# A change to a kernel

A Trainium2 kernel in raw Bass. Each change is traced through the code before it is run; then its result is given, and at the end why.

## The inputs

From the reference program:

~~~python
kernel_name = 'mk_sandwich_d2_jaxref_r4_2e6fb7'
~~~

The reference program's inputs, by name, type and shape:

~~~text
L0_attn_x: float32 [8, 1024, 256]
L0_attn_W_attn: float32 [256, 768]
L0_attn_b_attn: float32 [768]
L0_attn_W_proj: float32 [256, 256]
L0_attn_b_proj: float32 [256]
L0_ffn_w_router: float32 [256]
L0_ffn_W_qkv: float32 [768, 256]
L0_ffn_W_out: float32 [256, 256]
L0_ffn_g1: float32 [256]
L0_ffn_g2: float32 [256]
L0_ffn_W1: float32 [682, 256]
L0_ffn_W2: float32 [682, 256]
L0_ffn_W3: float32 [256, 682]
L1_attn_Wq: float32 [256, 256]
L1_attn_bq: float32 [256]
L1_attn_Wk: float32 [256, 256]
L1_attn_bk: float32 [256]
L1_attn_Wv: float32 [256, 256]
L1_attn_bv: float32 [256]
L1_attn_Wo: float32 [256, 256]
L1_attn_bo: float32 [256]
L1_attn_sample_idx: int32 [35]
L1_ffn_ln_gamma: float32 [256]
L1_ffn_ln_beta: float32 [256]
L1_ffn_fc1_q: int32 [256, 1024]
L1_ffn_fc1_scales: float32 [2, 1024]
L1_ffn_fc1_bias: float32 [1024]
L1_ffn_fc2_q: int32 [1024, 256]
L1_ffn_fc2_scales: float32 [8, 256]
L1_ffn_fc2_bias: float32 [256]
~~~

## The kernel

This version passes the check below. Parts that the changes do not touch are left out, as marked.

~~~python
import math
from contextlib import ExitStack
import numpy as np
import concourse.bass as bass
from concourse import mybir
F32 = mybir.dt.float32
BF16 = mybir.dt.bfloat16
I32 = mybir.dt.int32
U32 = mybir.dt.uint32
ALU = mybir.AluOpType
ACT = mybir.ActivationFunctionType
AX = mybir.AxisListType
P = 128
B, T, C = 8, 1024, 256
NT = T // P
# ... lines 16 to 25 left out
S = 35
# ... lines 27 to 32 left out
EPS_LN = 1e-5
# ... lines 34 to 47 left out
    def sb(self, name, shape, dt=F32):
        return self.stack.enter_context(self.nc.sbuf_tensor(name, shape, dt))
# ... lines 50 to 68 left out
def setup_attention(nc, io, w, ps):
    with Memory(nc) as m:
# ... lines 71 to 90 left out
        loads = [(wqkv_raw[:, :, :], io["L0_attn_W_attn"].rearrange("(k p) n -> p k n", p=P)),
# ... lines 92 to 97 left out
                 (w["router"][:, :], over_partitions(io["L0_ffn_w_router"]))]
        with nc.Block() as block:
            @block.sync
            def _(sp):
                with nc.allow_non_contiguous_dma(reason="a few columns of a bias"):
# ... lines 103 to 105 left out
            def _(g):
# ... lines 107 to 109 left out
                nc.gpsimd.memset(w["mhalf"][:, :], -0.5)
# ... lines 111 to 130 left out
            def _(v):
# ... lines 132 to 134 left out
                for src, dst, n in [(wqkv_raw[:, k, :], w["wqkv"][:, k, :], P) for k in range(KC)] \
                        + [(brow[:, :], brot[:, :], 1)]:
                    for qk in range(2):
                        a = src[:, qk * C:(qk + 1) * C].rearrange("p (n two) -> p n two", two=2)
                        o = dst[:, qk * C:(qk + 1) * C].rearrange("p (n two) -> p n two", two=2)
                        for into, x, y, op in ((0, 0, 1, ALU.subtract), (1, 1, 0, ALU.add)):
                            nc.vector.tensor_tensor(t0[0:n, :], a[:, :, x], ropec[0:n, :], ALU.mult)
                            nc.vector.tensor_tensor(t1[0:n, :], a[:, :, y], ropes[0:n, :], ALU.mult)
# ... lines 143 to 147 left out
                for k in range(KC):
                    nc.vector.tensor_copy(w["wqkv"][:, k, 2 * C:3 * C], wqkv_raw[:, k, 2 * C:3 * C])
                    nc.vector.tensor_scalar(bvrep[:, k, :], ones[:, :], bv[:, k:k + 1], None, ALU.mult)
# ... lines 151 to 156 left out
                nc.vector.tensor_tensor(w["bias_proj"][:, :], ps[:, 7, 0:C], bproj[:, :], ALU.add)
# ... lines 158 to 169 left out
def setup_rest_and_top_tokens(nc, io, w, ps):
    with Memory(nc) as m:
# ... lines 172 to 231 left out
        with nc.Block() as block:
            @block.sync
            def _(sp):
                with nc.allow_non_contiguous_dma(reason="a few columns of a bias"):
# ... lines 236 to 257 left out
            def _(v):
# ... lines 259 to 274 left out
                for n, (_, _, dst, _) in enumerate(quant):
                    v.wait_ge(unpacked, n + 1)
                    nc.vector.scalar_tensor_tensor(dst, dst, -128.0, scl[:, n % 2, :],
                                                   ALU.add, ALU.mult).then_inc(scaled, 1)
                nc.vector.drain()
                nc.vector.tensor_scalar(w["fc2"][:, :, :], w["fc2"][:, :, :], 0.5, None, ALU.mult)
                v.wait_ge(loaded, 16 * len(loads))
                nc.vector.tensor_scalar(w["fc2_b"][:, :], b2row[:, :], 0.5, None, ALU.mult)
# ... lines 283 to 304 left out
TABLES = {
    "ident": ([P, P], F32), "ident16": ([P, P], BF16), "mask_qk": ([P, P], BF16), "mask_kq": ([P, P], BF16),
    "zeros16": ([P, P], BF16), "zeros32": ([P, P], F32), "mask_f32": ([P, P], F32),
    "bdmask": ([P, HC, S1], F32), "mhalf": ([P, NT], F32),
# ... lines 309 to 311 left out
ATTENTION_WEIGHTS = {
    "wqkv": ([P, KC, 3 * C], F32), "bqk": ([P, 2 * KC], F32), "wproj": ([P, KC, C], F32),
    "bias_proj": ([P, C], F32), "router": ([P, C], F32),
# ... lines 315 to 341 left out
def steps_of_turn(tail, attention, head):
    if not attention:
        order = [("load_x",)] if head else []
        if tail:
# ... lines 346 to 349 left out
            order += [(kind, j) for kind in ("a_norm", "x1_stat", "xn1", "score") for j in range(NT)] + [("store",)]
        if head:
            order += [(kind, j) for kind in ("x_stat", "x_norm") for j in range(NT)] + [("xt", n, k) for n in range(NHALF) for k in range(KC)]
# ... lines 353 to 374 left out
    if head:
# ... lines 376 to 378 left out
        for t in range(4):
            put(13 + t, *[("x_norm", j) for j in tiles[2 * t:2 * t + 2]])
# ... lines 381 to 383 left out
        put(23, ("qk", 1, 0, 0), ("qk", 1, 0, 1))
        put(24, ("parts", 0, 0, 0))
        put(25, ("parts", 0, 0, 1), ("v", 0, 0))
        put(26, ("parts", 1, 0, 0), ("v", 0, 1))
        put(27, ("parts", 1, 0, 1))
        put(28, ("stack", 0))
    if tail:
        put(10, *[("a_norm", j) for j in tiles[0:2]])
        put(11, *[("a_norm", j) for j in tiles[2:8]])
        put(21, *[("x1_stat", j) for j in tiles[0:4]])
        put(22, *[("x1_stat", j) for j in tiles[4:6]])
        put(23, *[("x1_stat", j) for j in tiles[6:8]])
        put(33, *[("xn1", j) for j in tiles])
        put(34, *[("score", j) for j in tiles[0:4]])
        put(35, *[("score", j) for j in tiles[4:8]], ("store",))
    for s in range(SETS):
        if s + 1 < SETS or head:
            done = 0
            for g in range(9):
                upto = len(MU) * (g + 1) // 9
                put(s * n_eu + g, *[("max", s + 1, n) for n in range(done, upto)])
                done = upto
            put(s * n_eu + 9, ("rows", s + 1), ("nm", s + 1))
    order = []
    for t in range(SETS * n_eu + 1):
        rest = beside.get(t, [])
        cut = [rest[len(rest) * n // 3:len(rest) * (n + 1) // 3] for n in range(3)]
        if t < SETS * n_eu:
            for pair in range(2):
                order += [("exp", *divmod(t, n_eu), pair)] + cut[pair]
        if t:
            s, g = divmod(t - 1, n_eu)
            order.append(("av", s, g))
            if g == n_eu - 1 or EU[g + 1][0] != EU[g][0]:
                order.append(("y_out", s, EU[g][0]))
        order += cut[2]
    return order
def layer_stats(nc, stats, mv, tile, j):
    nc.vector.bn_stats(stats[:, j, :], tile)
    nc.vector.drain()
    return nc.vector.bn_aggr(mv[:, j, :], stats[:, j, :])
def rstd_of(nc, var, out, w, n, eps, ready, tmp, count):
# ... lines 426 to 437 stand in the diff
            "sq": m.sb("sq", [P, H, T], BF16),
            "sk": m.sb("sk", [P, H, T], BF16),
            "val": m.sb("val", [P, NT, H, 32]),
            "mx": m.sb("mx", [P, HS, NT, NHALF]),
            "nm": m.sb("nm", [P, HS, NT]),
            "nmr": m.sb("nmr", [HS * NT, P]),
            "nmp": m.sb("nmp", [HS * NT, PARTS, P], BF16),
            "pt": m.sb("pt", [P, 3, HS, BANK]),
            "yt": m.sb("yt", [P, SETS, T]),
            "rs": m.sb("rs", [P, 2, H]),
            "att": m.sb("att", [P, NT, C]),
# ... lines 449 to 456 stand in the diff
        e = {n: m.sem("a_" + n) for n in names}
        e["bank_filled"] = [m.sem(f"a_bank_filled{n}") for n in range(len(RING))]
        e["bank_taken"] = [m.sem(f"a_bank_taken{n}") for n in range(len(RING))]
        e["parts_out"] = [m.sem(f"a_parts_out{n}") for n in range(2 * KC)]
        e["stack_in"] = [m.sem(f"a_stack_in{n}") for n in range(KC)]
        e["nm_in"] = [m.sem(f"a_nm_in{s}") for s in range(SETS + 1)]
        with nc.Block() as block:
            @block.vector
            def _(v):
                nc.vector.memset(mem["val"][:, :, :, D:32], 0.0)
                nc.vector.memset(mem["sk"][ROWS:P, :, :], 1.0)
                nc.vector.memset(mem["mx"][:, :, :, :], -3e38)
                nc.vector.drain()
                nc.vector.memset(mem["val"][:, :, :, D:D + 1], 1.0)
        m.clear()
        attention_turn(nc, io, w, ps, mem, e, -1, tail=False, attention=False, head=True)
        m.clear()
        attention_turn(nc, io, w, ps, mem, e, 0, tail=False, attention=True, head=True)
        m.clear()
        with nc.Fori(1, B - 1) as b:
            attention_turn(nc, io, w, ps, mem, e, b, tail=True, attention=True, head=True)
            m.clear()
        attention_turn(nc, io, w, ps, mem, e, B - 1, tail=True, attention=True, head=False)
        m.clear()
        attention_turn(nc, io, w, ps, mem, e, B, tail=True, attention=False, head=False)
        m.clear()
def attention_turn(nc, io, w, ps, mem, e, b, tail, attention, head):
    order = steps_of_turn(tail, attention, head)
    numbers = {step: k for k, step in enumerate(s for s in order if s[0] in RING_STEPS)}
    filled, taken = e["bank_filled"], e["bank_taken"]
    n_eu = len(EU)
    x, xnt, qk, part, sq, sk, val = (mem[n] for n in ("x", "xnt", "qk", "part", "sq", "sk", "val"))
    mx, nm, nmr, nmp, pt, yt = (mem[n] for n in ("mx", "nm", "nmr", "nmp", "pt", "yt"))
    att, ynt, xr, sc = (mem[n] for n in ("att", "ynt", "xr", "sc"))
    R = HS * NT
    nth = {step: [s for s in order if s[0] == step[0]].index(step) for step in order}
    def bank_use(step):
        return numbers[step] % len(RING), numbers[step] // len(RING)
    def chunk_of(s):
        return s % SETS // SET_CHUNK
    with nc.Block() as block:
        @block.sync
        def _(sp):
            for step in order:
                kind, a = step[0], step[1:]
                if kind == "load_x":
                    sp.dma_start(x[:, :, :], io["x"][b + 1].rearrange("(j p) c -> p j c", p=P))\
                        .then_inc(e["x_in"], 16)
                elif kind == "load_xr":
                    sp.dma_start(xr[:, :, :], io["x"][b - 1].rearrange("(j p) c -> p j c", p=P))\
                        .then_inc(e["xr_in"], 16)
                elif kind == "parts":
                    r, chunk, n = a
                    if n == NHALF - 1:
                        sp.wait_ge(e["parts_ready"], nth[step] + 1)
                        sp.dma_start(io["parts"][2 * chunk + r].rearrange("a r t -> r a t"),
                                     part[:, r, :, :]).then_inc(e["parts_out"][2 * chunk + r], 16)
                elif kind == "stack":
                    chunk, = a
                    if attention and chunk == 0:
                        sp.wait_ge(e["exp_done"], 2 * n_eu * SET_CHUNK)
                    for r, dst, use in ((0, sq, Q_PARTS), (1, sk, K_PARTS)):
                        sp.wait_ge(e["parts_out"][2 * chunk + r], 16)
                        for c, p_ in enumerate(use):
                            sp.dma_start(dst[c * D:(c + 1) * D, chunk * HC:(chunk + 1) * HC, :],
                                         io["parts"][2 * chunk + r, p_].rearrange("(h d) t -> d h t", d=D))\
                                .then_inc(e["stack_in"][chunk], 16)
                elif kind == "nm":
                    s, = a
                    h0 = s % SETS * HS
                    sp.wait_ge(e["nmp_ready"], nth[step] + 1)
                    sp.dma_start(io["nm_parts"].rearrange("a r q -> r a q"), nmp[:, :, :]).then_inc(e["nm_out"], 16)
                    sp.wait_ge(e["nm_out"], 16 * (nth[step] + 1))
                    sp.dma_start(sq[ROWS:ROWS_M, h0:h0 + HS, :],
                                 io["nm_parts"].rearrange("a (h i) q -> a h (i q)", h=HS)).then_inc(e["nm_in"][s], 16)
                    sp.wait_ge(e["nm_in"][s], 16)
                elif kind == "store":
                    sp.wait_ge(e["x1_ready"], NT)
                    sp.dma_start(io["x1"][b - 1].rearrange("(j p) c -> p j c", p=P), xr[:, :, :])\
                        .then_inc(e["stored"], 16)
                    sp.wait_ge(e["xn1_ready"], NT)
                    sp.dma_start(io["xn1"][b - 1].rearrange("(j p) c -> p j c", p=P), att[:, :, :])\
                        .then_inc(e["stored"], 16)
            if tail:
                sp.wait_ge(e["stored"], 32)
        @block.gpsimd
        def _(g):
            for step in order:
# ... lines 545 to 556 stand in the diff
                        nc.gpsimd.tensor_tensor(xr[:, j, :], xr[:, j, :], att[:, j, :], ALU.add)\
# ... lines 558 to 565 stand in the diff
                kind, a = step[0], step[1:]
                if kind in RING_STEPS:
                    slot, uses = bank_use(step)
                if kind == "max":
                    s, n_unit = a
                    hh, i, half, n = MU[n_unit]
                    v.wait_ge(filled[slot], uses + 1)
                    nc.vector.reduce_max(mx[:, hh, i, half:half + 1], ps[:, RING[slot], 0:n], AX.X)\
                        .then_inc(taken[slot], 1)
                elif kind == "rows":
                    nc.vector.drain()
                    nc.vector.tensor_reduce(nm[:, :, :], mx[:, :, :, :], AX.X, ALU.max, negate=True)\
                        .then_inc(e["nm_ready"], 1)
                    v.wait_ge(filled[slot], uses + 1)
                    if nth[step]:
                        v.wait_ge(e["nm_out"], 16 * nth[step])
                    nc.vector.tensor_copy(nmr[:, :], ps[0:R, RING[slot], 0:P]).then_inc(taken[slot], 1)
                    nc.vector.drain()
                    nc.vector.tensor_copy(nmp[:, 0, :], nmr[:, :])
                    nc.vector.drain()
                    nc.vector.tensor_tensor(nmr[:, :], nmr[:, :], nmp[:, 0, :], ALU.subtract)
                    nc.vector.drain()
                    nc.vector.tensor_copy(nmp[:, 1, :], nmr[:, :])
                    nc.vector.drain()
                    nc.vector.tensor_tensor(nmp[:, 2, :], nmr[:, :], nmp[:, 1, :], ALU.subtract)\
                        .then_inc(e["nmp_ready"], 1)
                elif kind == "parts":
                    r, chunk, n = a
                    half = slice(n * BANK, (n + 1) * BANK)
                    slot, uses = bank_use(("qk", r, chunk, n))
                    v.wait_ge(taken[slot], uses + 1)
                    if nth[step] >= 2 * NHALF:
                        v.wait_ge(e["parts_out"][2 * (1 - chunk) + r], 16)
                    nc.vector.tensor_copy(part[:, r, 0, half], qk[:, r, half])
                    nc.vector.drain()
                    nc.vector.tensor_tensor(qk[:, r, half], qk[:, r, half], part[:, r, 0, half], ALU.subtract)
                    nc.vector.drain()
                    nc.vector.tensor_copy(part[:, r, 1, half], qk[:, r, half])
                    nc.vector.drain()
                    nc.vector.tensor_tensor(part[:, r, 2, half], qk[:, r, half], part[:, r, 1, half], ALU.subtract)\
                        .then_inc(e["parts_ready"], 1)
                elif kind == "x_stat":
                    j, = a
                    v.wait_ge(e["x_in"], 16)
# ... lines 610 to 621 stand in the diff
                    yq = ps[:, RING[slot], :].rearrange("p (h d) -> p h d", d=32)
                    nc.vector.reciprocal(mem["rs"][:, i % 2, :], yq[:, :, D])
                    nc.vector.drain()
                    nc.vector.tensor_tensor(att[:, i, :].rearrange("p (h d) -> p h d", d=D), yq[:, :, 0:D],
                                            spread(mem["rs"][:, i % 2, :], 2, D), ALU.mult)\
                        .then_inc(taken[slot], 1)
                elif kind == "proj":
                    i, = a
                    v.wait_ge(filled[slot], uses + 1)
                    nc.vector.tensor_tensor(att[:, i, :], ps[:, RING[slot], 0:C], w["bias_proj"][:, :], ALU.add)\
                        .then_inc(taken[slot], 1)
                    nc.vector.drain()
# ... lines 634 to 661 stand in the diff
                        nc.vector.tensor_copy(w["scores"][:, bass.ds(b - 1, 1), :], spread(sc[:, :], 1, 1))
        @block.tensor
        def _(pe):
            for step in order:
                kind, a = step[0], step[1:]
                if kind in RING_STEPS:
                    slot, uses = bank_use(step)
                    bank = RING[slot]
                    if uses:
                        pe.wait_ge(taken[slot], uses)
                if kind == "max":
                    s, n_unit = a
                    hh, i, half, n = MU[n_unit]
                    h = s % SETS * HS + hh
                    if n_unit == 0 and (s == SETS or s == SET_CHUNK):
                        pe.wait_ge(e["stack_in"][chunk_of(s)], 16 * 2 * len(Q_PARTS))
                    diag = (i * P) // BANK == half
                    last = nc.tensor.matmul(ps[:, bank, 0:n], sq[0:ROWS, h, i * P:(i + 1) * P],
                                            sk[0:ROWS, h, half * BANK:half * BANK + n], start=True, stop=not diag)
                    if diag:
                        last = nc.tensor.matmul(ps[:, bank, n - P:n], w["ident16"][:, :], w["mask_qk"][:, :],
                                                start=False, stop=True)
                    last.then_inc(filled[slot], 1)
                elif kind == "rows":
                    pe.wait_ge(e["nm_ready"], nth[step] + 1)
                    nc.tensor.transpose(ps[0:R, bank, 0:P], nm[:, :, :].rearrange("p h i -> p (h i)"),
                                        w["ident"][:, :]).then_inc(filled[slot], 1)
                elif kind == "exp":
                    s, g, pair = a
                    half, j, q0, n = EU[g]
                    if g == 0 and s:
                        pe.wait_ge(e["nm_in"][s], 16)
                    t = 2 * (s * n_eu + g) + pair
                    if t >= 2:
                        pe.wait_ge(e["exp_done"], t - 1)
                    for f in range(2):
                        h = s * HS + 2 * pair + f
                        bank = 2 + 2 * (t % 2) + f
                        diag = q0 == j * P
                        last = nc.tensor.matmul(ps[:, bank, 0:n], sk[0:ROWS_M, h, j * P:(j + 1) * P],
                                                sq[0:ROWS_M, h, q0:q0 + n], start=True, stop=not diag)
                        if diag:
# ... lines 704 to 722 left out
                elif kind == "xt":
                    n, k = a
                    pe.wait_ge(e["x_ready"], 4 * (n + 1))
# ... lines 726 to 752 left out
                elif kind == "t1":
                    i, = a
                    for s in range(SETS):
                        last = nc.tensor.transpose(ps[:, bank, s * P:(s + 1) * P],
                                                   yt[:, s, i * P:(i + 1) * P], w["ident"][:, :])
                    last.then_inc(filled[slot], 1)
                elif kind == "t2":
                    i, = a
                    slot1, uses1 = bank_use(("t1", i))
                    pe.wait_ge(taken[slot1], uses1 + 1)
                    for k in range(KC):
                        last = nc.tensor.transpose(ps[:, bank, k * P:(k + 1) * P],
                                                   att[:, i, k * P:(k + 1) * P], w["ident"][:, :])
                    last.then_inc(filled[slot], 1)
                elif kind == "proj":
                    i, = a
                    slot2, uses2 = bank_use(("t2", i))
                    pe.wait_ge(taken[slot2], uses2 + 1)
                    for k in range(KC):
                        last = nc.tensor.matmul(ps[:, bank, 0:C], ynt[:, i % 2, k, :], w["wproj"][:, k, :],
                                                start=(k == 0), stop=(k == KC - 1))
                    last.then_inc(filled[slot], 1)
        @block.scalar
        def _(act):
            for step in order:
                kind, a = step[0], step[1:]
                if kind in RING_STEPS:
                    slot, uses = bank_use(step)
                if kind == "exp":
                    s, g, pair = a
                    half, j, q0, n = EU[g]
                    u = s * n_eu + g
                    t = 2 * u + pair
                    act.wait_ge(e["s_full"], t + 1)
                    if u >= 3:
                        act.wait_ge(e["av_done"], u - 2)
                    bank = 2 + 2 * (t % 2)
                    nc.scalar.activation(pt[:, u % 3, 2 * pair:2 * pair + 2, 0:n], ps[:, bank:bank + 2, 0:n],
                                         ACT.Exp, scale=SCALE).then_inc(e["exp_done"], 1)
                elif kind == "y_out":
                    s, half = a
                    act.wait_ge(e["av_done"], s * n_eu + sum(1 for u in EU if u[0] <= half))
                    if tail and s == 0:
# ... lines 796 to 801 stand in the diff
                    nc.scalar.copy(xnt[:, k, n * BANK:(n + 1) * BANK], ps[:, RING[slot], :])\
                        .then_inc(taken[slot], 1)
                elif kind == "qk":
                    r, chunk, n = a
                    act.wait_ge(filled[slot], uses + 1)
                    if nth[step] >= 2 * NHALF:
                        act.wait_ge(e["parts_ready"], nth[step] - 2 * NHALF + 1)
                    nc.scalar.activation(qk[:, r, n * BANK:(n + 1) * BANK], ps[:, RING[slot], :], ACT.Identity,
                                         bias=w["bqk"][:, r * KC + chunk:r * KC + chunk + 1])\
                        .then_inc(taken[slot], 1)
                elif kind == "v":
                    chunk, n = a
                    act.wait_ge(filled[slot], uses + 1)
                    if attention and chunk == 0:
                        act.wait_ge(e["av_done"], SET_CHUNK * n_eu)
                    nc.scalar.copy(val[:, 4 * n:4 * n + 4, chunk * HC:(chunk + 1) * HC, 0:D],
                                   ps[:, RING[slot], :].rearrange("p (j h d) -> p j h d", j=4, d=D))\
                        .then_inc(taken[slot], 1)
                elif kind == "t2":
                    i, = a
                    act.wait_ge(filled[slot], uses + 1)
                    if i >= 2:
                        slot2, uses2 = bank_use(("proj", i - 2))
                        act.wait_ge(filled[slot2], uses2 + 1)
                    nc.scalar.copy(ynt[:, i % 2, :, :],
                                   ps[:, RING[slot], 0:C].rearrange("p (k t) -> p k t", k=KC))\
                        .then_inc(taken[slot], 1)
SLOTS = 4
PAIR_STEPS = ("xs", "hnt", "q_t", "k_t", "val", "s", "pt", "o", "ot", "xa", "hnt2", "gate", "up", "ff",
              "put", "xt", "xst", "ks", "q", "qt", "ms")
def mod_steps(pick, block_out, post):
    tiles = range(NT)
    of_pick = {"oh", "xs", "hn", "hnt", "k_t", "q_t", "val", "s", "less", "exp", "sum"}
    of_block = {"keep_xs", "pt", "o", "ot", "xa", "hn2", "hnt2", "gate", "up", "ff"}
    order = [("keep_xs",), ("pt", 0), ("oht",)] + [("oh", j) for j in tiles]
    order += [("pt", 1), ("put", 0), ("o",), ("put", 1), ("ot",), ("xs",)] + [("a_norm", j) for j in tiles]
    order += [("hn",), ("xa",), ("hnt",), ("hn2",), ("k_t",), ("q_t",), ("val",), ("hnt2",)]
    order += [("x2_stat", j) for j in tiles] + [("gate",), ("up",), ("s", 0)] + [("xn2", j) for j in tiles]
    order += [("xt", 0), ("s", 1), ("xt", 1), ("ff",), ("xst",), ("q", 0), ("less",), ("ks",), ("q", 1)]
    order += [("qt", 0), ("qt", 1), ("exp",)] + [("ms", j) for j in tiles] + [("sum",), ("measure",)]
    return [step for step in order if (pick if step[0] in of_pick else block_out if step[0] in of_block else post)]
def mod_loop(nc, io, w, ps):
    with Memory(nc) as m:
        mem = {
# ... lines 846 to 853 left out
            "junk": m.sb("cjunk", [P, C]),
# ... lines 855 to 860 left out
            "vtmp": m.sb("cvtmp", [P, NT]), "rstd": m.sb("crstd", [P, NT]),
# ... lines 862 to 865 left out
        names = """first_in next_in oh_ready oht_ready xs_ss rms_step rms_ready xs_kept hn_ready
            less_ready exp_done xa_ss rms2_step rms2_ready hn2_ready silu_ready delta_ready a_stat a_rstd a_norm x2_ready
# ... lines 868 to 872 left out
        with nc.Block() as block:
            @block.sync
            def _(sp):
                sp.dma_start(mem["idxb"][:, :], over_partitions(io["top_tokens"][0, :])).then_inc(e["first_in"], 16)
                sp.dma_start(mem["xm"][:, :, :], io["xn1"][0].rearrange("(j p) c -> p j c", p=P))\
# ... lines 878 to 880 left out
        mod_turn(nc, io, w, ps, mem, e, 0, pick=True, block_out=False, post=False, next_pick=True, next_post=False)
        m.clear()
        mod_turn(nc, io, w, ps, mem, e, 1, pick=True, block_out=True, post=False, next_pick=True, next_post=True)
# ... lines 884 to 889 left out
        mod_turn(nc, io, w, ps, mem, e, B, pick=False, block_out=True, post=True, next_pick=False, next_post=True)
# ... lines 891 to 894 left out
def mod_turn(nc, io, w, ps, mem, e, b, pick, block_out, post, next_pick, next_post):
# ... lines 896 to 898 left out
    (xm, idxb, oh, xs, hn, hnt, qt, kbd, val, sm, smx, ssum, ss, stmp, srs, junk, xs1, pt, o, ot, xa, hn2, hnt2, gate,
     delta, x, xn, idxc, oht, stats, mv, vtmp, rstd, xnt, xst, ks, ksbd, q, qtt, mm) = (mem[n] for n in """xm idxb oh xs
        hn hnt qt kbd val sm smx ssum ss stmp srs junk xs1 pt o ot xa hn2 hnt2 gate delta x xn idxc oht stats mv vtmp
        rstd xnt xst ks ksbd q qtt mm""".split())
# ... lines 903 to 915 left out
    with nc.Block() as block:
        @block.sync
        def _(sp):
            if next_pick:
                until_filled(sp, "xs")
                sp.dma_start(idxb[:, :], over_partitions(io["top_tokens"][b + 1, :])).then_inc(e["next_in"], 16)
                sp.dma_start(xm[:, :, :], rows("xn1", b + 1)).then_inc(e["next_in"], 16)
# ... lines 923 to 929 left out
            if next_post:
# ... lines 931 to 936 left out
                sp.dma_start(xn[:, :, :], rows("xn1", b - 1)).then_inc(e["next_in"], 16)
# ... lines 938 to 947 left out
        def _(g):
            for step in order:
# ... lines 950 to 952 left out
                elif kind == "hn":
                    g.wait_ge(e["xs_ss"], 1)
                    nc.gpsimd.tensor_scalar(stmp[:, 0:1], ss[:, 0:1], 1.0 / C, EPS_RMS, ALU.mult, ALU.add)\
                        .then_inc(e["rms_step"], 1)
                    g.wait_ge(e["rms_step"], 1)
                    nc.gpsimd.tensor_tensor(srs[:, 0:1], stmp[:, 0:1], w["mhalf"][:, 0:1], ALU.pow)\
                        .then_inc(e["rms_ready"], 1)
                elif kind == "hn2":
                    g.wait_ge(e["xa_ss"], 1)
                    nc.gpsimd.tensor_scalar(stmp[:, 1:2], ss[:, 1:2], 1.0 / C, EPS_RMS, ALU.mult, ALU.add)\
                        .then_inc(e["rms2_step"], 1)
                    g.wait_ge(e["rms2_step"], 1)
                    nc.gpsimd.tensor_tensor(srs[:, 1:2], stmp[:, 1:2], w["mhalf"][:, 0:1], ALU.pow)\
                        .then_inc(e["rms2_ready"], 1)
                elif kind == "a_norm" and a[0] == 0:
                    g.wait_ge(e["a_stat"], 1)
                    rstd_of(nc, mv[:, :, 1], rstd[:, :], w, NT, EPS_LN, e["pool_step"], vtmp[:, :], 1)\
                        .then_inc(e["a_rstd"], 1)
                elif kind == "x2_stat":
                    j, = a
                    g.wait_ge(e["a_norm"], j + 1)
                    nc.gpsimd.tensor_tensor(x[:, j, :], x[:, j, :], xn[:, j, :], ALU.add)\
                        .then_inc(e["x2_ready"], 1)
                elif kind == "xn2" and a[0] == 0:
                    g.wait_ge(e["x2_stat"], 1)
                    rstd_of(nc, mv[:, :, 1], rstd[:, :], w, NT, EPS_LN, e["pool_step"], vtmp[:, :], 2)\
                        .then_inc(e["x2_rstd"], 1)
        @block.vector
        def _(v):
            for step in order:
# ... lines 983 to 991 left out
                elif kind == "xs":
# ... lines 993 to 997 left out
                    nc.vector.scalar_tensor_tensor(junk[:, :], xs[:, :], 1.0, xs[:, :], ALU.mult, ALU.mult,
                                                   accum_out=ss[:, 0:1]).then_inc(e["xs_ss"], 1)
                elif kind == "hn":
                    v.wait_ge(e["rms_ready"], 1)
                    nc.vector.scalar_tensor_tensor(hn[:, :], xs[:, :], srs[:, 0:1], w["g1"][:, :],
                                                   ALU.mult, ALU.mult).then_inc(e["hn_ready"], 1)
                elif kind == "k_t":
                    v.wait_ge(filled[slot], uses + 1)
                    for k in range(KC):
                        last = nc.vector.tensor_tensor(kbd[:, k, :, :], spread(one[:, k * P:(k + 1) * P], 1, HC),
                                                       w["bdmask"][:, :, 0:1].to_broadcast([P, HC, P]), ALU.mult)
                    last.then_inc(taken[slot], 1)
                elif kind == "s":
# ... lines 1011 to 1014 left out
                    nc.vector.scalar_tensor_tensor(sm[:, HC * n:HC * (n + 1), :],
                                                   both.rearrange("p two (h k) -> p (two h) k", k=P), SCALE,
                                                   spread(w["mask_f32"][:, :], 1, HC), ALU.mult, ALU.add)\
# ... lines 1018 to 1029 left out
                elif kind == "o":
                    v.wait_ge(filled[slot], uses + 1)
                    nc.vector.tensor_tensor(o[:, :, :], one[:, 0:C].rearrange("p (h d) -> p h d", d=D),
                                            spread(ssum[:, :], 2, D), ALU.mult).then_inc(taken[slot], 1)
                elif kind == "xa":
                    v.wait_ge(filled[slot], uses + 1)
                    v.wait_ge(e["xs_kept"], 1)
                    nc.vector.tensor_tensor(xa[:, :], one[:, 0:C], xs1[:, :], ALU.add).then_inc(taken[slot], 1)
                    nc.vector.drain()
                    nc.vector.scalar_tensor_tensor(junk[:, :], xa[:, :], 1.0, xa[:, :], ALU.mult, ALU.mult,
                                                   accum_out=ss[:, 1:2]).then_inc(e["xa_ss"], 1)
                elif kind == "hn2":
                    v.wait_ge(e["rms2_ready"], 1)
                    nc.vector.scalar_tensor_tensor(hn2[:, :], xa[:, :], srs[:, 1:2], w["g2"][:, :],
                                                   ALU.mult, ALU.mult).then_inc(e["hn2_ready"], 1)
                elif kind == "up":
                    v.wait_ge(filled[slot], uses + 1)
                    until_taken(v, "gate")
                    nc.vector.tensor_tensor(gate[:, :, :],
                                            both.rearrange("p two (f t) -> p (two f) t", t=P)[:, 0:FT, :],
                                            gate[:, :, :], ALU.mult).then_inc(taken[slot], 1)
                elif kind == "ff":
# ... lines 1052 to 1054 left out
                    nc.vector.tensor_tensor(delta[:, :], one[:, 0:C], xa[:, :], ALU.add).then_inc(taken[slot], 1)
                    nc.vector.drain()
                    nc.vector.tensor_tensor(delta[:, :], delta[:, :], xs1[:, :], ALU.subtract)\
# ... lines 1058 to 1061 left out
                elif kind == "put":
# ... lines 1063 to 1065 left out
                    nc.vector.tensor_tensor(xn[:, tiles, :].rearrange("p j c -> p (j c)"),
                                            xn[:, tiles, :].rearrange("p j c -> p (j c)"),
                                            both.rearrange("p two n -> p (two n)"), ALU.add).then_inc(taken[slot], 1)
# ... lines 1069 to 1076 left out
                elif kind == "a_norm":
                    j, = a
                    v.wait_ge(e["a_rstd"], 1)
                    nc.vector.tensor_scalar(xn[:, j, :], xn[:, j, :], mv[:, j, 0:1], rstd[:, j:j + 1],
                                            ALU.subtract, ALU.mult).then_inc(e["a_norm"], 1)
# ... lines 1082 to 1087 left out
                elif kind == "xn2":
                    j, = a
                    v.wait_ge(e["x2_rstd"], 1)
                    nc.vector.tensor_scalar(xn[:, j, :], x[:, j, :], mv[:, j, 0:1], rstd[:, j:j + 1],
                                            ALU.subtract, ALU.mult).then_inc(e["xn2_ready"], 1)
# ... lines 1093 to 1096 left out
                elif kind == "ks":
                    v.wait_ge(filled[slot], uses + 1)
                    for k in range(KC):
                        last = nc.vector.tensor_scalar(ks[:, k, 0:S], one[:, k * S:(k + 1) * S],
                                                       w["ps_bk"][:, k:k + 1], None, ALU.add)
# ... lines 1102 to 1105 left out
                    nc.vector.tensor_scalar(ks[:, :, S:S1], ks[:, :, S:S1], 1.0 / S, None, ALU.mult)
                    nc.vector.drain()
                    for k in range(KC):
                        nc.vector.tensor_tensor(ksbd[:, k, :, :], spread(ks[:, k, :], 1, HC), w["bdmask"][:, :, :],
                                                ALU.mult).then_inc(e["ksbd_ready"], 1)
                elif kind == "q":
                    n, = a
                    v.wait_ge(filled[slot], uses + 1)
                    nc.vector.tensor_tensor(q[:, 4 * n:4 * n + 4, :],
                                            both.rearrange("p two (j c) -> p (two j) c", c=C),
                                            spread(w["ps_bq"][:, :], 1, 4), ALU.add).then_inc(taken[slot], 1)
                elif kind == "ms":
# ... lines 1118 to 1122 left out
                    nc.vector.tensor_tensor(mm[:, j, :, :], mm[:, j, :, :], of_heads[:, :, :, S],
                                            ALU.subtract).then_inc(taken[slot], 1)
# ... lines 1125 to 1256 left out
        def _(act):
            chunks = {"hnt": hnt, "q_t": qt, "ot": ot, "hnt2": hnt2}
            for step in order:
# ... lines 1260 to 1273 left out
                elif kind == "exp":
                    act.wait_ge(e["less_ready"], 1)
                    for h in range(H):
                        last = nc.scalar.activation(sm[:, h, :], sm[:, h, :], ACT.Exp, bias=smx[:, h:h + 1],
# ... lines 1278 to 1292 left out
def top_queries(nc, io, w, ps):
    with Memory(nc) as m:
        full = m.sem("d_full")
        ready = m.sem("d_ready")
# ... lines 1297 to 1301 left out
        with nc.Block() as block:
# ... lines 1303 to 1308 left out
            def _(v):
# ... lines 1310 to 1322 left out
                nc.vector.tensor_copy(idxf[:, :], idx[:, :]).then_inc(ready, 1)
            @block.sync
            def _(sp):
                sp.wait_ge(ready, 1)
# ... lines 1327 to 1332 left out
def prob_steps(attention, forward):
# ... lines 1334 to 1343 left out
    norms = [(kind, j) for kind in ("a_norm", "x3_stat", "hh", "hh_stat", "hn") for j in tiles]
# ... lines 1345 to 1348 left out
    after = [("r_norm", j) for j in tiles]
# ... lines 1350 to 1364 left out
def prob_loop(nc, io, w, ps):
    with Memory(nc) as m:
        oh = m.sb("eoh", [P, NT, HU])
        mem = {
# ... lines 1369 to 1380 left out
            "stats": m.sb("estats", [P, NT, 6]), "rstd": m.sb("erstd", [P, NT]), "vtmp": m.sb("evtmp", [P, NT]),
            "mv": m.sb("emv", [P, NT, 2]), "fmv": m.sb("efmv", [P, NT, 2]), "fstats": m.sb("efstats", [P, NT, 6]),
            "att": m.sb("eatt", [P, NT, C]), "x": m.sb("ex", [P, NT, C]), "hh": m.sb("ehh", [P, NT, C]),
            "ht": m.sb("eht", [P, KC, T]), "yb": m.sb("eyb", [P, F2T, BANK]),
        }
        names = """x_in next_in first_in oh_ready oht_ready xnt_full xnt_ready qb_full qbd_ready kt_full kt_ready
            v_full v_ready s_full nb_ready exp_ready pn_ready pt_full pt_ready_a pt_ready_v vm_full vmr_ready ot_full
            obd_ready g_full g_ready base_full base_ready ctx_full ctx_ready a_rstd a_norm x3_ready x3_stat
# ... lines 1389 to 1408 left out
        prob_turn(nc, io, w, ps, mem, e, 0, attention=True, forward=False, following=True)
# ... lines 1410 to 1415 left out
        prob_turn(nc, io, w, ps, mem, e, B, attention=False, forward=True, following=False)
        m.clear()
def prob_turn(nc, io, w, ps, mem, e, b, attention, forward, following):
    order = prob_steps(attention, forward)
    (xn, q, idxb, idxc, oh, pt, oht, xnt, kt, vv, qbd, obd, nmx, nb, sums, pr, vm, vmr, mean1, gg, base, stats,
     rstd, mv, fmv, fstats, att, x, hh, ht, yb) = (mem[n] for n in """xn q idxb idxc oh pt oht xnt kt vv qbd obd nmx nb
        sums pr vm vmr mean1 gg base stats rstd mv fmv fstats att x hh ht yb""".split())
    with nc.Block() as block:
# ... lines 1424 to 1449 left out
        def _(g):
            if not forward:
                return
            def rstd_step(var, n, done):
                rstd_of(nc, var, rstd[:, :], w, NT, EPS_LN, e["pool_step"], mem["vtmp"][:, :], n)\
                    .then_inc(e[done], 1)
            rstd_step(mv[:, :, 1], 1, "a_rstd")
            g.wait_ge(e["x_in"], 16)
            for j in range(NT):
                g.wait_ge(e["a_norm"], j + 1)
                nc.gpsimd.tensor_tensor(x[:, j, :], x[:, j, :], att[:, j, :], ALU.add).then_inc(e["x3_ready"], 1)
# ... lines 1461 to 1464 left out
            for j in range(NT):
                g.wait_ge(e["hn_ready"], j + 1)
                nc.gpsimd.tensor_tensor(hh[:, j, :], hh[:, j, :], w["fc2_b"][:, :], ALU.add)\
# ... lines 1468 to 1470 left out
            for j in range(NT):
                g.wait_ge(e["r_norm"], j + 1)
                nc.gpsimd.tensor_tensor(x[:, j, :], x[:, j, :], hh[:, j, :], ALU.add).then_inc(e["out_ready"], 1)
        @block.vector
        def _(v):
            def normalise(dst, src, moments, j, ready):
                nc.vector.tensor_scalar(dst[:, j, :], src[:, j, :], moments[:, j, 0:1], rstd[:, j:j + 1],
                                        ALU.subtract, ALU.mult).then_inc(e[ready], 1)
            for step in order:
# ... lines 1480 to 1488 left out
                elif kind == "qtop":
                    k, = a
                    v.wait_ge(e["qb_full"], k + 1)
                    nc.vector.tensor_tensor(qbd[:, k, k * HALF:(k + 1) * HALF].rearrange("p (h u) -> p h u", u=S),
                                            ps[:, 4 + k, 0:HALF].rearrange("p (h u) -> p h u", u=S),
                                            w["bdmask"][:, :, 0:S], ALU.mult).then_inc(e["qbd_ready"], 1)
                elif kind == "v":
                    j, = a
                    v.wait_ge(e["v_full"], j + 1)
                    nc.vector.tensor_tensor(vv[:, j, :], ps[:, 4 + j % 2, 0:C], w["ps_bv"][:, :],
                                            ALU.add).then_inc(e["v_ready"], 1)
                elif kind == "s":
# ... lines 1501 to 1505 left out
                    nc.vector.tensor_scalar(nb[:, mt:mt + 1], nmx[:, mt:mt + 1], SCALE, None,
                                            ALU.mult).then_inc(e["nb_ready"], 1)
# ... lines 1508 to 1514 left out
                elif kind == "pt":
# ... lines 1516 to 1519 left out
                    nc.vector.tensor_scalar(pr[:, mt % 3, :], pr[:, mt % 3, :], sums[:, mt:mt + 1], None,
                                            ALU.mult).then_inc(e["pn_ready"], 1)
# ... lines 1522 to 1525 left out
                elif kind == "base":
                    v.wait_ge(e["base_full"], 1)
                    nc.vector.tensor_tensor(base[:, :], ps[:, 2, 0:C], w["ps_bo"][:, :], ALU.add)\
                        .then_inc(e["base_ready"], 1)
                elif kind == "ot":
                    k, = a
                    v.wait_ge(e["ot_full"], k + 1)
                    nc.vector.scalar_tensor_tensor(
                        obd[:, k, k * HALF:(k + 1) * HALF].rearrange("p (h u) -> p h u", u=S),
                        ps[:, k, 0:HALF].rearrange("p (h u) -> p h u", u=S), vm[:, k:k + 1],
                        w["bdmask"][:, :, 0:S], ALU.subtract, ALU.mult).then_inc(e["obd_ready"], 1)
                elif kind == "ctx":
# ... lines 1538 to 1541 left out
                    nc.vector.tensor_tensor(att[:, j, :], ps[:, 2 + j % 2, 0:C], base[:, :],
                                            ALU.add).then_inc(e["ctx_ready"], 1)
                    nc.vector.drain()
                    layer_stats(nc, stats, mv, att[:, j, :], j)
                elif kind == "a_norm":
                    v.wait_ge(e["a_rstd"], 1)
                    normalise(att, att, mv, a[0], "a_norm")
# ... lines 1549 to 1564 left out
                elif kind == "hn":
                    v.wait_ge(e["hh_rstd"], 1)
                    normalise(att, hh, fmv, a[0], "hn_ready")
                elif kind == "f2":
# ... lines 1569 to 1571 left out
                    nc.vector.tensor_tensor(hh[:, j, :], ps[:, 6 + j % 2, 0:C], hh[:, j, :],
                                            ALU.add).then_inc(e["r_ready"], 1)
# ... lines 1574 to 1581 left out
        def _(pe):
# ... lines 1583 to 1587 left out
            for step in order:
# ... lines 1589 to 1687 left out
                elif kind == "ht":
# ... lines 1689 to 1692 left out
                    turned(att, 6 + k % 2, n, k, "ht_full")
# ... lines 1694 to 1716 left out
        def _(act):
            for step in order:
# ... lines 1719 to 1723 left out
                elif kind == "kt":
# ... lines 1725 to 1727 left out
                    nc.scalar.activation(kt[:, cc, n * BANK:(n + 1) * BANK], ps[:, u % 2, :], ACT.Identity,
                                         bias=w["ps_bk"][:, cc:cc + 1]).then_inc(e["kt_ready"], 1)
                elif kind == "s":
# ... lines 1731 to 1735 left out
                    nc.scalar.activation(pr[:, mt % 3, :].rearrange("p (n t) -> p n t", n=NHALF),
                                         ps[0:MR, b0:b0 + 2, :], ACT.Exp, bias=nb[:, mt:mt + 1], scale=SCALE,
# ... lines 1738 to 1747 left out
                elif kind == "ht":
                    n, k = a
                    act.wait_ge(e["ht_full"], KC * n + k + 1)
                    nc.scalar.activation(ht[:, k, n * BANK:(n + 1) * BANK], ps[:, 6 + k % 2, :], ACT.Identity,
                                         scale=w["gamma"][:, k:k + 1],
                                         bias=w["beta"][:, k:k + 1]).then_inc(e["ht_ready"], 1)
                elif kind == "f1":
# ... lines 1755 to 1758 left out
                    nc.scalar.activation(yb[:, f, :], ps[:, 6 + f % 2, :], ACT.Silu,
                                         bias=w["fc1_b"][:, f:f + 1]).then_inc(e["y_ready"], 1)
# ... lines 1761 to 1780 left out
_SCRATCH = {"parts": ((2 * KC, PARTS, P, T), BF16), "nm_parts": ((PARTS, HS * NT, P), BF16),
            "x1": ((B, T, C), F32), "xn1": ((B, T, C), F32),
# ... lines 1783 to 1802 left out
~~~

## The check

Each version is built for the chip and then run in the instruction-level simulator with its race detector on. The run must end, and the outputs must be finite and agree with the reference within bounds. A version can fail by a data race, a semaphore race, a deadlock, NaN or inf, wrong values, a read of memory that it has not written, or a refusal by the build. The simulator fills memory that was never written with NaN and refuses most reads of bytes that still belong to an earlier tile.

## Change 1, to the kernel above

~~~diff
--- before.py
+++ after.py
@@ -426,12 +426,19 @@
     nc.gpsimd.tensor_scalar(tmp, var, eps, None, ALU.add).then_inc(ready, 1)
     nc.gpsimd.wait_ge(ready, count)
     return nc.gpsimd.tensor_tensor(out, tmp, w["mhalf"][:, 0:n], ALU.pow)
+def rstd_and_shift(nc, moments, rstd, shift, w, tmp, ready, count):
+    nc.gpsimd.tensor_scalar(tmp, moments[:, :, 1], EPS_LN, None, ALU.add).then_inc(ready, 1)
+    nc.gpsimd.tensor_scalar(shift, moments[:, :, 0], -1.0, None, ALU.mult).then_inc(ready, 1)
+    nc.gpsimd.wait_ge(ready, count + 2)
+    nc.gpsimd.tensor_tensor(rstd, tmp, w["mhalf"][:, 0:NT], ALU.pow).then_inc(ready, 1)
+    nc.gpsimd.wait_ge(ready, count + 3)
+    return nc.gpsimd.tensor_tensor(shift, shift, rstd, ALU.mult)
 def attention_loop(nc, io, w, ps):
     with Memory(nc) as m:
         mem = {
             "x": m.sb("x", [P, NT, C]),
             "hstats": m.sb("hstats", [P, NT, 6]), "hmv": m.sb("hmv", [P, NT, 2]),
-            "hrstd": m.sb("hrstd", [P, NT]), "htmp": m.sb("htmp", [P, NT]),
+            "hrstd": m.sb("hrstd", [P, NT]), "htmp": m.sb("htmp", [P, NT]), "hshift": m.sb("hshift", [P, NT]),
             "xnt": m.sb("xnt", [P, KC, T]),
             "qk": m.sb("qk", [P, 2, T]),
             "part": m.sb("part", [P, 2, PARTS, T], BF16),
@@ -449,8 +456,8 @@
             "ynt": m.sb("ynt", [P, 2, KC, P]),
             "xr": m.sb("xr", [P, NT, C]),
             "tstats": m.sb("tstats", [P, NT, 6]), "tmv": m.sb("tmv", [P, NT, 2]),
-            "trstd": m.sb("trstd", [P, NT]), "ttmp": m.sb("ttmp", [P, NT]),
-            "sc": m.sb("sc", [P, NT]), "junk": m.sb("junk", [P, 2, C], BF16),
+            "trstd": m.sb("trstd", [P, NT]), "ttmp": m.sb("ttmp", [P, NT]), "tshift": m.sb("tshift", [P, NT]),
+            "sc": m.sb("sc", [P, NT]), "junk": m.sb("junk", [P, NT, C], BF16),
         }
         names = """x_in x_stat head_step x_rstd x_ready
             parts_ready nm_ready nmp_ready nm_out s_full exp_done av_done yt_ready xr_in a_stat tail_step a_rstd a_norm x1_ready x1_stat x1_rstd xn1_ready stored""".split()
@@ -545,12 +552,12 @@
                 kind = step[0]
                 if kind == "x_norm" and step[1] == 0:
                     g.wait_ge(e["x_stat"], 1)
-                    rstd_of(nc, mem["hmv"][:, :, 1], mem["hrstd"][:, :], w, NT, EPS_LN, e["head_step"],
-                            mem["htmp"][:, :], 1).then_inc(e["x_rstd"], 1)
+                    rstd_and_shift(nc, mem["hmv"], mem["hrstd"][:, :], mem["hshift"][:, :], w, mem["htmp"][:, :],
+                                   e["head_step"], 0).then_inc(e["x_rstd"], 1)
                 elif kind == "a_norm" and step[1] == 0:
                     g.wait_ge(e["a_stat"], 1)
-                    rstd_of(nc, mem["tmv"][:, :, 1], mem["trstd"][:, :], w, NT, EPS_LN, e["tail_step"],
-                            mem["ttmp"][:, :], 1).then_inc(e["a_rstd"], 1)
+                    rstd_and_shift(nc, mem["tmv"], mem["trstd"][:, :], mem["tshift"][:, :], w, mem["ttmp"][:, :],
+                                   e["tail_step"], 0).then_inc(e["a_rstd"], 1)
                     g.wait_ge(e["xr_in"], 16)
                     for j in range(NT):
                         g.wait_ge(e["a_norm"], j + 1)
@@ -558,8 +565,8 @@
                             .then_inc(e["x1_ready"], 1)
                 elif kind == "xn1" and step[1] == 0:
                     g.wait_ge(e["x1_stat"], 1)
-                    rstd_of(nc, mem["tmv"][:, :, 1], mem["trstd"][:, :], w, NT, EPS_LN, e["tail_step"],
-                            mem["ttmp"][:, :], 2).then_inc(e["x1_rstd"], 1)
+                    rstd_and_shift(nc, mem["tmv"], mem["trstd"][:, :], mem["tshift"][:, :], w, mem["ttmp"][:, :],
+                                   e["tail_step"], 3).then_inc(e["x1_rstd"], 1)
         @block.vector
         def _(v):
             for step in order:
@@ -610,12 +617,6 @@
                     last = layer_stats(nc, mem["hstats"], mem["hmv"], x[:, j, :], j)
                     if j == NT - 1:
                         last.then_inc(e["x_stat"], 1)
-                elif kind == "x_norm":
-                    j, = a
-                    v.wait_ge(e["x_rstd"], 1)
-                    nc.vector.tensor_scalar(x[:, j, :], x[:, j, :], mem["hmv"][:, j, 0:1],
-                                            mem["hrstd"][:, j:j + 1], ALU.subtract, ALU.mult)\
-                        .then_inc(e["x_ready"], 1)
                 elif kind == "t1":
                     i, = a
                     v.wait_ge(filled[slot], uses + 1)
@@ -634,28 +635,16 @@
                     last = layer_stats(nc, mem["tstats"], mem["tmv"], att[:, i, :], i)
                     if i == NT - 1:
                         last.then_inc(e["a_stat"], 1)
-                elif kind == "a_norm":
-                    j, = a
-                    v.wait_ge(e["a_rstd"], 1)
-                    nc.vector.tensor_scalar(att[:, j, :], att[:, j, :], mem["tmv"][:, j, 0:1],
-                                            mem["trstd"][:, j:j + 1], ALU.subtract, ALU.mult)\
-                        .then_inc(e["a_norm"], 1)
                 elif kind == "x1_stat":
                     j, = a
                     v.wait_ge(e["x1_ready"], j + 1)
                     last = layer_stats(nc, mem["tstats"], mem["tmv"], xr[:, j, :], j)
                     if j == NT - 1:
                         last.then_inc(e["x1_stat"], 1)
-                elif kind == "xn1":
-                    j, = a
-                    v.wait_ge(e["x1_rstd"], 1)
-                    nc.vector.tensor_scalar(att[:, j, :], xr[:, j, :], mem["tmv"][:, j, 0:1],
-                                            mem["trstd"][:, j:j + 1], ALU.subtract, ALU.mult)\
-                        .then_inc(e["xn1_ready"], 1)
                 elif kind == "score":
                     j, = a
-                    nc.vector.drain()
-                    nc.vector.scalar_tensor_tensor(mem["junk"][:, j % 2, :], att[:, j, :], 1.0, w["router"][:, :],
+                    v.wait_ge(e["xn1_ready"], j + 1)
+                    nc.vector.scalar_tensor_tensor(mem["junk"][:, j, :], att[:, j, :], 1.0, w["router"][:, :],
                                                    ALU.mult, ALU.mult, accum_out=sc[:, j:j + 1])
                     if j == NT - 1:
                         nc.vector.drain()
@@ -796,6 +785,21 @@
                         for done in [("t1", i) for i in range(NT)]:
                             act.wait_ge(taken[bank_use(done)[0]], bank_use(done)[1] + 1)
                     nc.scalar.copy(yt[:, s, half * BANK:(half + 1) * BANK], ps[:, 6, :]).then_inc(e["yt_ready"], 1)
+                elif kind == "x_norm":
+                    j, = a
+                    act.wait_ge(e["x_rstd"], 1)
+                    nc.scalar.activation(x[:, j, :], x[:, j, :], ACT.Identity, scale=mem["hrstd"][:, j:j + 1],
+                                         bias=mem["hshift"][:, j:j + 1]).then_inc(e["x_ready"], 1)
+                elif kind == "a_norm":
+                    j, = a
+                    act.wait_ge(e["a_rstd"], 1)
+                    nc.scalar.activation(att[:, j, :], att[:, j, :], ACT.Identity, scale=mem["trstd"][:, j:j + 1],
+                                         bias=mem["tshift"][:, j:j + 1]).then_inc(e["a_norm"], 1)
+                elif kind == "xn1":
+                    j, = a
+                    act.wait_ge(e["x1_rstd"], 1)
+                    nc.scalar.activation(att[:, j, :], xr[:, j, :], ACT.Identity, scale=mem["trstd"][:, j:j + 1],
+                                         bias=mem["tshift"][:, j:j + 1]).then_inc(e["xn1_ready"], 1)
                 elif kind == "xt":
                     n, k = a
                     act.wait_ge(filled[slot], uses + 1)
~~~

### Trace

1. The hunks in order:
 - `rstd_and_shift` is added on Pool. It uses moments, rstd, shift and tmp, and makes three increments of `ready`.
 - `hshift` is added, [P, 8] fp32.
 - `tshift` is added, and `junk` grows from [P,2,C] to [P,8,C] bf16.
 - Pool `x_norm` and `a_norm` call the helper with counts 0 and 0 on `head_step` and `tail_step`.
 - Pool `xn1` calls it with count 3 on `tail_step`.
 - Vector loses `x_norm`, with its wait on `x_rstd`.
 - Vector loses `a_norm` and `xn1`, with their waits on `a_rstd` and `x1_rstd`. `score` swaps its drain for `v.wait_ge(e["xn1_ready"], j + 1)` and writes `junk[:, j, :]`.
 - Scalar gains `x_norm`, `a_norm` and `xn1` as Identity activations.

2. Helper counts. The first tail call makes `tail_step` 1 and 2 with the two `tensor_scalar`s, and `ready, count + 2` waits for 2. `pow` makes 3, and `count + 3` waits for 3. The second call makes 4 and 5 and waits for 0+3+2 = 5, then 6 and waits for 6. The last multiply increments only `a_rstd`, `x1_rstd` or `x_rstd`. `head_step` goes 2, then 3. No other step's increment can meet these waits, and `m.clear()` separates the turns. The counts close.

3. Pool hazards inside the helper. The Trainium skill's GPSIMD page says consecutive Pool instructions are not a barrier between cores. `pow` reads `tmp` after the wait at +2. The multiply reads `shift` and `rstd` after +2 and +3. It reads and writes `shift` element for element in place, which is harmless.

4. Second tail call against the first. Could `tshift` be rewritten under a scalar read? Pool has passed `g.wait_ge(e["a_norm"], j + 1)` up to 8, and every `a_norm` activation increments on completion. So `tshift` and `trstd` are free. `ttmp` was last read by `pow`, which was waited for at 3.

5. Moments. Could `x1_stat` overwrite `tmv` while Pool reads column 0 or 1? Both Pool reads finish before value 2, then `a_rstd`, the `a_norm`s and the adds follow, and Vector's `v.wait_ge(e["x1_ready"], j + 1)` comes after those. In the other direction, Pool waits for `x1_stat`, which is attached to the last `bn_aggr`. A drain precedes that instruction, so aggregates 0 to 6 have finished. `hmv` is guarded the same way by `x_stat`.

6. Scalar `x_norm`. It writes `x` in place and has no wait on `x_in`. Vector waited for `x_in` at 16, read all eight tiles, drained, and signalled `x_stat`. Pool signalled `x_rstd` after that. So both the DMA write and the statistics reads precede the activation. PE waits for `x_ready` at 4 and 8, and scalar increments in tile order, since its queue is strict FIFO. The next load of `x` is in another block.

7. Scalar `a_norm`. `att[:, i, :]` is last written by the `proj` add, then drained, then read by `bn_stats`. Tile 7's aggregate raises `a_stat` to 1. PE's `t2` reads of `att` come before each `proj` fill, which the vector add waited for. Pool then reads tile j after `a_norm` reaches j+1, where tile 0 needs 1 and tile 7 needs 8. This closes.

8. Scalar `xn1`. It reads `xr` and writes `att`. All eight Pool adds completed before Vector's `x1_stat` waits, and `x1_rstd` follows those. The adds were the last readers of the old `att`. The `x1` store reads `xr` alongside scalar, which is two reads. The `xn1` store waits for `xn1_ready` at 8. So neither buffer is touched without an order.

9. `score` without its drain. Tile 0 needs `xn1_ready` at 1, tile 3 needs 4, tile 7 needs 8, each incremented by the activation that wrote that tile. Would write-after-write on `junk` now be unguarded? The index is j, so eight instructions write eight distinct rows, and the `sc` columns are distinct too. The drain before the `scores` copy remains, and `junk` from one turn to the next is separated by the block end.

10. Vector neighbours of the removed blocks. `rows` has its own drain ahead of the reduce over `mx`. `parts` drains between each dependent pair, and `proj` drains before its statistics. The removed `tensor_scalar`s carried no drain, so no vector pair loses one except at `score`, covered in step 9.

11. Deadlock: scalar can now block on Pool. Every engine follows one `order`. `a_norm` sits at 10 and 11. Pool, held in its add loop, needs scalar's `a_norm` 7 at 11, before `x_norm` 0 at 13. Scalar between 10 and 11 needs only exp work of set 0, which waits on PE and not on Pool. At 13, `x_rstd` needs `x_stat`, whose positions are in lines left out. At 33, `x1_rstd` needs `x1_stat`, put at 21 to 23.

12. Could an `xt` copy on scalar stand before the `x_norm` that feeds it? That would now hang, because one queue does both. The `xt` positions are in left-out lines. The printed short order for a head-only turn puts all `x_norm` before `xt`, and the printed `x_norm` puts end at 16 while `qk` (consumer of `xnt`) starts by 23. Nothing printed shows an inversion. In the tail-only turn the kinds run `a_norm`, `x1_stat`, `xn1`, `score`, `store`, which is acyclic.

13. Legality. Identity with per-partition `scale` and `bias` from SBUF matches the operands ScalarE takes, pointer scale and bias in fp32. Pool touches only SBUF. The moments views are [P,8] with step 2 inside the partition, and dim 0 stays the partitions. `hshift` and `tshift` are written whole by Pool before any scalar read, so no NaN is read.

14. Space. `junk` goes from 1024 to 4096 bytes and the shifts add 64, so growth is 3136 bytes per partition. The unseen weight names keep the full total from being formed. The buffers visible or derived (`sq` and `sk` at 32768 each, `pt` 24576, `val` and `yt` 16384 each, `part` 12288, others) come to about 185 KB, plus about 14 KB of printed tables and attention weights. That is near 199 KB against about 212,800 bytes, leaving roughly 14 KB for unseen entries.

15. Values. (x − m)·r becomes x·r + (−m·r). The sign is right: the shift is mean × −1, then × rstd. The Trainium skill's ScalarE page gives the affine as one fused multiply-add. The difference is fp32 rounding, of order 1e-7 where means are small. A selection by router score could flip only on a near tie, which is a small residual risk.

16. Weighing. No fault was found. The riskiest new access is scalar's `xn1` overwrite of `att` after Pool's adds. It is closed by `act.wait_ge(e["x1_rstd"], 1)`, which follows `x1_stat` and all eight `x1_ready`. What remains is the unseen `xt` placement, unseen space and near ties in selection. The forecast is a pass.

Verdict before the run: it passes the check (chance of passing: 86 in 100).

### Result

The version passed the check.

## Why change 1 passed

A near version failed with a data race:

~~~text
RaceCondition: Single-core race (core 0)
WRITE(junk) without proper synchronization with prior op WRITE(junk) which is DVE instruction #669, but this WRITE is only synchronized with DVE instructions through #667.
Prior Instruction I-3684 : DVE TensorScalarPtr wait:S[a_xn1_ready]>=1 out=[dt.bfloat16@junk_set:[[512, 128], [1, 256]], dt.float32@sc_set:[[8, 128], [1, 1]]] in=[dt.float32@att_set:[[2048, 128], [1, 256]], 1, dt.float32@w_router_set:[[256, 128], [1, 256]]] op0=AluOpType.mult reverse0=False op1=AluOpType.mult reverse1=False apply_transpose=False is_tensor_scalar_addr=False is_scalar_tensor_tensor=True is_tensor_tensor_scan=False negate_second_output=False 
[cut]
~~~

From that version to this one:

~~~diff
--- before.py
+++ after.py
@@ -458,5 +458,5 @@
             "tstats": m.sb("tstats", [P, NT, 6]), "tmv": m.sb("tmv", [P, NT, 2]),
             "trstd": m.sb("trstd", [P, NT]), "ttmp": m.sb("ttmp", [P, NT]), "tshift": m.sb("tshift", [P, NT]),
-            "sc": m.sb("sc", [P, NT]), "junk": m.sb("junk", [P, 2, C], BF16),
+            "sc": m.sb("sc", [P, NT]), "junk": m.sb("junk", [P, NT, C], BF16),
         }
         names = """x_in x_stat head_step x_rstd x_ready
@@ -645,5 +645,5 @@
                     j, = a
                     v.wait_ge(e["xn1_ready"], j + 1)
-                    nc.vector.scalar_tensor_tensor(mem["junk"][:, j % 2, :], att[:, j, :], 1.0, w["router"][:, :],
+                    nc.vector.scalar_tensor_tensor(mem["junk"][:, j, :], att[:, j, :], 1.0, w["router"][:, :],
                                                    ALU.mult, ALU.mult, accum_out=sc[:, j:j + 1])
                     if j == NT - 1:
~~~

The easiest place to break was the run of `score` instructions on Vector. Before the change, `nc.vector.drain()` stood ahead of each one, so two `junk` slots could be reused safely. The change replaces that drain with `v.wait_ge(e["xn1_ready"], j + 1)`. That wait orders Vector behind the ScalarE write of `att`, but not behind Vector's own earlier `score` writes to `junk`.

The near version kept `[P, 2, C]` and `junk[:, j % 2, :]`. Its message gives the prior write as I-3684, which waits for `a_xn1_ready` at 1 (tile 0) and writes `junk` with a partition step of 512 elements, which is two slots of 256. The later writer is not named. It is likely tile 2, the next user of slot 0, and it was synchronized only through DVE #667 while the prior write is #669.

Here `[P, NT, C]` with `junk[:, j, :]` gives the eight tiles of a turn eight separate rows, and `sc[:, j:j + 1]` was already separate. No two scores in a turn write the same bytes. The turns are separate blocks.

The rule comes from the message: a second write to the same bytes on Vector needs completed synchronization, and queue order did not count. Whether the near version harms a chip is not run.

The trace in hindsight. The forecast was right. Step 9 decided it: it asked whether `junk` writes lost their guard with the drain, and closed that on eight distinct rows.

Step 8 is false in "All eight Pool adds completed before Vector's `x1_stat` waits". The wait for tile j is `j + 1`, so it covers adds 0 to j, and only the wait at 8 covers all eight. Its conclusion holds, because `x1_stat` is signalled by the tile 7 aggregate, after that wait.

Steps 11, 12 and 14 leaned on left-out lines: the `x_stat` and `xt` positions and the unseen buffers. The pass settles that no deadlock, space refusal or out-of-bounds value difference arises under the check, including the near-tie doubt of step 15.

To carry over. When a drain between same-engine instructions is replaced by a wait on another engine's semaphore, check every scratch output the drain also ordered, even one nobody reads, and count its slots against the instructions now left unordered.
